# A change to a kernel

A Trainium2 kernel in raw Bass for eight cores. Each change is traced through the code before it is run; then its result is given, and at the end why.

## The inputs

From the reference program:

~~~python
kernel_name = 'mk_sandwich_d1_jaxref_1024_84814b'
def setup_inputs(seed: int = 0):
    np.random.seed(seed)
    _w = jnp.asarray
    def _L0_attn_setup():
        import jax, jax.numpy as jnp
        import numpy as np
        HIDDEN = 1024
        HEADS = 16
        HEAD_DIM = HIDDEN // HEADS
        SCALE = HEAD_DIM ** (-0.5)
        EPS = 1e-06
        key = jax.random.key(seed)
        k1, k2, k3, k4, k5 = jax.random.split(key, 5)
        B, S = (2, 2048)
        std = HIDDEN ** (-0.5)
        return {'x': jax.random.normal(k1, (B, S, HIDDEN), dtype=jnp.float32), 'Wq': jax.random.normal(k2, (HIDDEN, HIDDEN), dtype=jnp.float32) * std, 'Wk': jax.random.normal(k3, (HIDDEN, HIDDEN), dtype=jnp.float32) * std, 'Wv': jax.random.normal(k4, (HIDDEN, HIDDEN), dtype=jnp.float32) * std, 'Wo': jax.random.normal(k5, (HIDDEN, HIDDEN), dtype=jnp.float32) * std}
    _L0_attn_in = _L0_attn_setup()
    def _L0_ffn_setup():
        import jax, jax.numpy as jnp
        import numpy as np
        D_IN, D_HID = (1024, 4096)
        def _ternary(key, shape):
            return jax.random.randint(key, shape, -1, 2).astype(jnp.float32)
        def _tlin(x, w, s):
            return jnp.einsum('bsi,oi->bso', x, w) * s
        key = jax.random.key(seed)
        ks = jax.random.split(key, 12)
        inv = lambda fan: 1.0 / np.sqrt(fan).astype(np.float32)
        return {'x': jax.random.normal(ks[0], (4, 2048, D_IN), dtype=jnp.float32), 'w1_w': _ternary(ks[1], (D_HID, D_IN)), 'w1_s': jax.random.uniform(ks[2], (D_HID,), dtype=jnp.float32) * inv(D_IN), 'w2_w': _ternary(ks[3], (D_HID, D_IN)), 'w2_s': jax.random.uniform(ks[4], (D_HID,), dtype=jnp.float32) * inv(D_IN), 'h1_w': _ternary(ks[5], (D_HID, D_HID)), 'h1_s': jax.random.uniform(ks[6], (D_HID,), dtype=jnp.float32) * inv(D_HID), 'h2_w': _ternary(ks[7], (D_HID, D_HID)), 'h2_s': jax.random.uniform(ks[8], (D_HID,), dtype=jnp.float32) * inv(D_HID), 'w3_w': _ternary(ks[9], (D_IN, D_HID)), 'w3_s': jax.random.uniform(ks[10], (D_IN,), dtype=jnp.float32) * inv(D_HID)}
    _L0_ffn_in = _L0_ffn_setup()
    _d = {
        "L0_attn_x": _L0_attn_in["x"],
        "L0_attn_Wq": _L0_attn_in["Wq"],
        "L0_attn_Wk": _L0_attn_in["Wk"],
        "L0_attn_Wv": _L0_attn_in["Wv"],
        "L0_attn_Wo": _L0_attn_in["Wo"],
        "L0_ffn_w1_w": _L0_ffn_in["w1_w"],
        "L0_ffn_w1_s": _L0_ffn_in["w1_s"],
        "L0_ffn_w2_w": _L0_ffn_in["w2_w"],
        "L0_ffn_w2_s": _L0_ffn_in["w2_s"],
        "L0_ffn_h1_w": _L0_ffn_in["h1_w"],
        "L0_ffn_h1_s": _L0_ffn_in["h1_s"],
        "L0_ffn_h2_w": _L0_ffn_in["h2_w"],
        "L0_ffn_h2_s": _L0_ffn_in["h2_s"],
        "L0_ffn_w3_w": _L0_ffn_in["w3_w"],
        "L0_ffn_w3_s": _L0_ffn_in["w3_s"],
    }
    _x0 = _d["L0_attn_x"]
    _d["L0_attn_x"] = jax.random.normal(jax.random.fold_in(jax.random.key(seed), 1), (2, 8192, 1024), dtype=_x0.dtype)
    del _x0
    return _d
~~~

## The kernel

This version passes the check below. Parts that the changes do not touch are left out, as marked.

~~~python
import numpy as np
from contextlib import ExitStack
import concourse.bass as bass
import concourse.mybir as mybir
from concourse.bass_utils import run_bass_kernel_spmd
F32 = mybir.dt.float32
BF16 = mybir.dt.bfloat16
AF = mybir.ActivationFunctionType
ALU = mybir.AluOpType
D, NH, DH, NCD, DHID, NCH = 1024, 16, 64, 8, 4096, 32
S_ALL, T_OWN = 8192, 2048
QT = 512
NQT = T_OWN // QT
BLK = 512
NBLK = S_ALL // BLK
NKC = S_ALL // 128
CK = 1024
NCK = S_ALL // CK
EPS_LN = 1e-5
EPS_ATT = 1e-6
ATT_SCALE = DH ** -0.5
INV_SQRT2 = 0.7071067811865476
WO0, W12_0, H1_0, H2_0, W3_0, NWB = 0, 2, 18, 50, 82, 90
ENGS = ("pe", "act", "dve", "sy", "gp")
class Item:
    def __init__(self, cost, fn, blk=None, last=False):
        self.w, self.fn, self.blk, self.last = cost, fn, blk, last
class Builder:
    def __init__(self):
        self.nc = bass.Bass("TRN2", target_bir_lowering=False)
        self.ctx = ExitStack()
        self.streams = {e: [] for e in ENGS}
        self.sems, self.cnt = {}, {}
        self.waited = {e: {} for e in ENGS}
    def sem(self, name):
        self.sems[name] = self.ctx.enter_context(self.nc.semaphore(name))
        self.cnt[name] = 0
        return name
    def emit(self, eng, fn, waits=(), inc=None, n=1):
        need = {}
        for s, v in waits:
            if v > self.waited[eng].get(s, 0):
                need[s] = max(v, need.get(s, 0))
        self.waited[eng].update(need)
        wl = [(self.sems[s], v) for s, v in need.items()]
        if inc is None:
            inc = eng
        self.cnt[inc] += n
        h = self.sems[inc]
        def closure(e, fn=fn, wl=wl, h=h, n=n):
            for hw, v in wl:
                e.wait_ge(hw, v)
            fn(e).then_inc(h, n)
        self.streams[eng].append(closure)
        return (inc, self.cnt[inc])
    def dma(self, eng, dst, src, sem, waits=()):
        return self.emit(eng, lambda e: e.dma_start(dst, src), waits, inc=sem, n=16)
    def act(self, out, in_, func, waits, **more):
        return self.emit("act", lambda e: e.activation(out, in_, func, **more), waits)
    def now(self, *engs):
        return [(s, self.cnt[s]) for s in engs if self.cnt[s] > 0]
    def put_off(self, ticks, fn):
        if ticks:
            self.steps.append((self.ticks + ticks, fn))
        else:
            fn()
    def tick(self):
        self.ticks += 1
        due = [fn for t, fn in self.steps if t <= self.ticks]
        self.steps = [(t, fn) for t, fn in self.steps if t > self.ticks]
        for fn in due:
            fn()
    def place(self, name, cols, dtype, off_kb, parts=128):
        off = int(off_kb * 1024)
        t = self.nc.alloc_sbuf_tensor_at(name, [parts, cols], dtype, offset=self.base + off)
        return t
    def tensors(self):
        nc = self.nc
        def din(n, s):
            return nc.dram_tensor(n, s, F32, kind="ExternalInput").ap()
        self.xT = din("xT", [NBLK, 128, NCD * BLK])
        self.xr = din("xr", [NKC, 128, D])
        self.wqkv = {n: din(n, [128, NCD * D]) for n in ("wq", "wk", "wv")}
        self.wb = din("wb", [NWB, 128, 4096])
        self.s1, self.s2 = din("s1", [128, NCH]), din("s2", [128, NCH])
        self.hs1, self.hs2 = din("hs1", [128, NCH]), din("hs2", [128, NCH])
        self.s3 = din("s3", [128, NCD])
        self.ident = din("ident", [128, 128])
        self.out = nc.dram_tensor("out", [NQT, NCD, 128, QT], F32, kind="ExternalOutput").ap()
        self.K_sc = nc.dram_tensor("K_sc", [NCD, 128, S_ALL], BF16).ap()
        self.V_sc = nc.dram_tensor("V_sc", [NCD, 128, S_ALL], BF16).ap()
        self.Q_sc = nc.dram_tensor("Q_sc", [NQT, NCD, 128, QT], BF16).ap()
        self.y1_sc = nc.dram_tensor("y1_sc", [NQT, NCD, 128, QT], F32).ap()
        self.slab = self.ctx.enter_context(nc.sbuf_tensor("slab", [128, 207 * 1024], mybir.dt.uint8))
        self.base = nc.sbuf_base - 207 * 1024
        P = self.place
        o = 0.0
        self.wtil = [P(f"wtil{i}", 2048, BF16, o + 4 * i) for i in range(3)]
        o += 12
        self.acc = [P(f"acc{i}", 1024, F32, o + 4 * i) for i in range(2)]
        o += 8
        self.rhi, self.rlo = P("rhi", 1024, BF16, o), P("rlo", 1024, BF16, o + 2)
        o += 4
        self.otmp, self.rec = P("otmp", 512, F32, o), P("rec", 512, F32, o + 2)
        o += 4
        self.obuf = P("obuf", NCD * QT, BF16, o)
        o += 8
        self.qring = [P(f"qring{i}", QT, BF16, o + i) for i in range(2)]
        o += 2
        small = o
        def sm(name, cols, dtype=F32):
            nonlocal small
            t = P(name, cols, dtype, small)
            small += -(-cols * (4 if dtype == F32 else 2) // 32) * 32 / 1024
            return t
        self.onesb = sm("onesb", 128, BF16)
        self.onesf = sm("onesf", 128)
        self.idt = sm("idt", 128)
        self.rk, self.rv = sm("rk", NKC), sm("rv", NKC)
        self.s1b, self.s2b = sm("s1b", NCH), sm("s2b", NCH)
        self.hs1b, self.hs2b = sm("hs1b", NCH), sm("hs2b", NCH)
        self.he1, self.he2 = sm("he1", NCH), sm("he2", NCH)
        self.hh1, self.hh2 = sm("hh1", NCH), sm("hh2", NCH)
        self.s3b = sm("s3b", 8)
        self.epsl = sm("epsl", 8)
        self.mva = sm("mva", 2 * NKC)
        self.bns = [sm(f"bns{i}", 12) for i in range(2)]
        self.dg = [sm(f"dg{i}", 128) for i in range(2)]
        o = 43.0
        assert small <= o, small
        b = o
        self.wf = {}
        self.wbf = {n: P(n + "b", NCD * D, BF16, b + 16 * i) for i, n in enumerate(("wq", "wk", "wv"))}
        self.xTb = [P(f"xTb{i}", NCD * BLK, BF16, b + 48 + 8 * i) for i in range(2)]
        self.xrb = [P(f"xrb{i}", D, F32, b + 64 + 4 * i) for i in range(2)]
        self.kblk = [P(f"kblk{i}", NCD * BLK, BF16, b + 72 + 8 * i) for i in range(2)]
        self.vblk = [P(f"vblk{i}", NCD * BLK, BF16, b + 88 + 8 * i) for i in range(2)]
        self.oacc = P("oacc", NCD * QT, F32, b + 104)
        self.rsacc = P("rsacc", NCD // 2 * 1024, F32, b + 120)
        self.rs64 = P("rs64", NCD // 2 * QT, F32, b + 136)
        self.q0 = P("q0", NCD * QT, BF16, b + 152)
        self.qst = [P("qst0", QT, BF16, b + 160), P("qst1", QT, BF16, b + 163)]
        self.Rb = [P("Rb0", QT, F32, b + 161), P("Rb1", QT, F32, 24)]
        self.stgB = P("stgB", NCD * D, F32, b + 88)
        self.stgA = P("stgA", NCD * D, F32, b + 120)
        self.io = [P(f"io{i}", QT, F32, b + 2 * i) for i in range(4)]
        self.y1b = P("y1b", NCD * QT, BF16, b + 8)
        self.ln2 = P("ln2", NCD * QT, BF16, b + 8)
        self.wring = [P(f"wring{i}", 4096, BF16, b + 16 + 8 * i) for i in range(3)]
        self.tmp = [P(f"tmp{i}", QT, F32, b + 40 + 2 * i) for i in range(4)]
        self.asq = P("asq", NCD * 2 * QT, BF16, b + 48)
        self.y1 = P("y1", NCD * QT, F32, b + 48)
        self.kring = [P(f"kring{i}", CK, BF16, b + 64 + 2 * i) for i in range(4)]
        self.fb1 = P("fb1", NCH * QT, BF16, b + 72)
        self.fb2 = P("fb2", NCH * QT, BF16, b + 104)
        self.f = P("f", NCD * QT, BF16, b + 104)
        self.fsq = P("fsq", NCD * QT, BF16, b + 112)
        self.tmp += [P(f"tmp{i}", QT, F32, b + 136 + 2 * (i - 4)) for i in (4, 5)]
        self.y1sq = [P(f"y1sq{i}", QT, BF16, b + (140 + i if i < 4 else 156 + i)) for i in range(NCD)]
        self.vring = [P(f"vring{i}", CK, BF16, b + 144 + 2 * i) for i in range(4)]
        self.lnm = [P(f"lnm{i}", QT, F32, b + 152 + 2 * i) for i in range(2)]
        self.lnr = [P(f"lnr{i}", QT, F32, b + 156 + 2 * i) for i in range(2)]
        self.rsx = P("rsx", QT, F32, b + 154)
        self.xs = [P(f"xs{i}", QT, F32, b + (64 if i < 4 else 136) + 2 * i) for i in range(NCD)]
        self.qst8 = [P(f"qst8_{i}", QT, BF16, 12 + i) for i in range(8)]
        ps = lambda n, c: self.ctx.enter_context(nc.psum_tensor(n, [128, c], F32))
        self.psS = ps("psS", 2048)
        self.psO = ps("psO", 512)
        self.psF = [ps(f"psF{i}", 512) for i in range(3)]
    def semaphores(self):
        names = ["pe", "act", "dve", "gp", "ld_c", "ld_wf0", "ld_wf1", "ld_wf2", "ld_wf3", "ld_wv0", "ld_wv1", "ld_wv2",
                 "ld_wv3", "ld_wq0", "ld_wq1", "ld_wq2", "ld_wq3",
                 "ld_x0", "ld_x1", "ld_r0", "ld_r1", "ld_w0", "ld_w1", "ld_w2",
                 "ld_k0", "ld_k1", "ld_k2", "ld_k3", "ld_v0", "ld_v1", "ld_v2", "ld_v3", "ld_q0", "ld_q1",
                 "ld_i0", "ld_i1", "ld_i2", "ld_i3", "st_k0", "st_k1", "st_v0", "st_v1", "st_q0", "st_q1", "st_q2", "st_q3", "st_q4", "st_q5", "st_q6", "st_q7", "st_y",
                 "st_o0", "st_o1", "st_o2", "st_o3"]
        for s in names:
            self.sem(s)
    def bank(self):
        i = self.fq.pop(0)
        return i, self.f_free[i]
    def give(self, i, waits):
        self.f_free[i] = list(waits)
        self.fq.append(i)
    def tslot(self):
        i = self.tn % 6
        self.tn += 1
        return i, self.t_free[i]
    def start(self):
        E = self.emit
        self.fq, self.f_free = [0, 1, 2], [[], [], []]
        E("gp", lambda e: e.memset(self.onesb[:], 1.0))
        E("gp", lambda e: e.memset(self.onesf[:], 1.0))
        self.ones_ok = [E("gp", lambda e: e.memset(self.epsl[:], EPS_LN))]
        self.xfree = [[], []]
        self.load_x(0)
        toks = {}
        quarter = [slice(i * 2 * D, (i + 1) * 2 * D) for i in range(4)]
        toks["wk"] = [self.dma("sy", self.stgA[:, sl], self.wqkv["wk"][:, sl], f"ld_wf{i}")
                      for i, sl in enumerate(quarter)]
        self.rfree = [[], []]
# ... lines 202 to 206 left out
        for src, dst in ((self.s1, self.s1b), (self.s2, self.s2b), (self.hs1, self.hs1b),
                         (self.hs2, self.hs2b), (self.ident, self.idt)):
# ... lines 209 to 241 left out
    def fold(self, stg, dst, toks, slot):
# ... lines 243 to 252 left out
        for g in range(4):
            sums = bass.AP(self.psS, o + g * 256, [[2048, 128], [0, NCD], [1, 256]])
            cols = lambda t, g=g: bass.AP(t, g * 256, [[NCD * D, 128], [D, NCD], [1, 256]])
            toks.append(self.emit("dve", lambda e, sums=sums, cols=cols: e.scalar_tensor_tensor(
                cols(dst), sums, -1.0 / D, cols(stg), ALU.mult, ALU.add), [last]))
        self.s_free[slot] = [toks[-1]]
        return toks
    def load_x(self, b, waits=()):
        p = b % 2
        src = self.xT[b if b < NBLK else b - NBLK + 2]
        self.xtok[b] = self.dma("gp", self.xTb[p][:], src, f"ld_x{p}", self.xfree[p] + list(waits))
    def load_r(self, t):
        p = t % 2
        self.xr_tok[t] = self.dma("sy", self.xrb[p][:], self.xr[t], f"ld_r{p}", self.rfree[p])
    def stats_tile(self, t):
        p = t % 2
        E = self.emit
        for h in range(2):
            E("dve", lambda e, h=h: e.bn_stats(self.bns[p][:, h * 6:h * 6 + 6],
                                               self.xrb[p][:, h * 512:h * 512 + 512]), [self.xr_tok[t]])
        self.rfree[p] = self.now("dve")
        if t + 2 < NKC:
            self.load_r(t + 2)
        self.var_ok = E("dve", lambda e: e.bn_aggr(self.mva[:, 2 * t:2 * t + 2], self.bns[p][:, 0:12]),
                        self.now("dve"))
    def stats_rows(self, t0, t1):
        var = bass.AP(self.mva, 2 * t0 + 1, [[2 * NKC, 128], [2, t1 - t0]])
        a = self.act(self.rv[:, t0:t1], var, AF.Ln, [self.var_ok] + self.ones_ok, bias=self.epsl[:, 0:1])
        a = self.act(self.rv[:, t0:t1], self.rv[:, t0:t1], AF.Exp, [a], scale=-0.5)
        d = self.emit("dve", lambda e: e.tensor_scalar_mul(self.rk[:, t0:t1], self.rv[:, t0:t1], ATT_SCALE), [a])
        for t in range(t0, t1):
            self.r_ok[t] = [a, d]
    def proj_items(self, pos):
        E = self.emit
# ... lines 287 to 292 left out
            def mm(e):
                for ic in range(NCD):
                    i = e.matmul(self.psF[bk][:], self.wbf["wk"][:, ic * D + oc * 128: ic * D + oc * 128 + 128],
                                 x[:, ic * BLK:(ic + 1) * BLK], start=(ic == 0), stop=(ic == NCD - 1))
                return i
# ... lines 298 to 312 left out
            def mm(e):
                for ic in range(NCD):
                    i = e.matmul(self.psF[bk][:], x[:, ic * BLK + tk * 128: ic * BLK + tk * 128 + 128],
                                 self.wbf["wv"][:, ic * D + oh * 512: ic * D + oh * 512 + 512],
                                 start=(ic == 0), stop=(ic == NCD - 1))
                return i
# ... lines 319 to 332 left out
        def r_diag(j):
            tg = b * 4 + j
            i = j % 2
            rst[j] = E("dve", lambda e: e.tensor_scalar_mul(self.dg[i][:], self.idt[:], self.rv[:, tg:tg + 1]),
                       self.c_ok + self.r_ok[tg] + self.dg_free[i])
        def r_mm(j, fw):
            i, bk = j % 2, rst["bk"]
            t = E("pe", lambda e: e.matmul(self.psF[bk][:, j * 128:(j + 1) * 128], self.onesf[:], self.dg[i][:],
                                           start=True, stop=True), [rst[j]] + self.ones_ok + fw)
            self.dg_free[i] = [t]
            return t
        def r_a():
            r_diag(0)
            r_diag(1)
        def r_b():
            rst["bk"], fw = self.bank()
            r_mm(0, fw)
            r_mm(1, fw)
            r_diag(2)
            r_diag(3)
        def r_c():
            r_mm(2, [])
            t = r_mm(3, [])
            a = self.act(Rb[:], self.psF[rst["bk"]][:], AF.Copy, [t] + self.rb_free[pos % 2])
            self.give(rst["bk"], [a])
            self.rb_ok[pos % 2] = [a]
        def q_item(oc):
            bk, fw = self.bank()
            def mm(e):
                for ic in range(NCD):
                    i = e.matmul(self.psF[bk][:], self.wbf["wq"][:, ic * D + oc * 128: ic * D + oc * 128 + 128],
                                 x[:, ic * BLK:(ic + 1) * BLK], start=(ic == 0), stop=(ic == NCD - 1))
                return i
# ... lines 366 to 381 left out
        if pos < NBLK:
            for oc in range(NCD):
                items.append(Item(8, lambda oc=oc: k_item(oc)))
            for tk in range(4):
                for oh in range(2):
                    items.append(Item(8, lambda tk=tk, oh=oh: v_item(tk, oh)))
        if pos < 2 or pos >= NBLK:
            items += [Item(0, r_a), Item(0, r_b), Item(0, r_c)]
            for oc in range(NCD):
                items.append(Item(8, lambda oc=oc: q_item(oc)))
        return items
    def x_done(self, b):
        self.xfree[b % 2] = self.now("pe")
        if b + 2 < NBLK + 2:
            self.load_x(b + 2)
    def att_batch(self, kt, koff, k_w, vt, voff, v_w, q_ap, q_w, kcg, first, last, add, done, evac=None,
                  rs=None):
        E = self.emit
        rs = rs or (first, last)
        w = self.wn % 3
        self.wn += 1
        sig = []
        for j in range(2):
            def mm(e, j=j):
                for h in range(2):
                    i = e.matmul(self.psS[:, j * 1024 + h * 512: j * 1024 + h * 512 + 512],
                                 kt[h * 64:h * 64 + 64, koff + j * 128: koff + j * 128 + 128],
                                 q_ap[h * 64:h * 64 + 64], start=True, stop=True)
                return i
            t = E("pe", mm, k_w + q_w + self.s_free[j])
            a = self.act(self.wtil[w][:, j * 1024:(j + 1) * 1024], self.psS[:, j * 1024:(j + 1) * 1024], AF.Sigmoid,
                         [t] + self.w_free[w] + self.r_ok[kcg + j], scale=self.rk[:, kcg + j:kcg + j + 1])
            self.s_free[j] = [a]
            sig.append(a)
        s_tok = t
        prev, self.pend = self.pend, None
        if prev is not None:
            prev()
        def pv():
            def mm(e):
                for j in range(2):
                    for h in range(2):
                        i = e.matmul(self.psO[h * 64:h * 64 + 64, :],
                                     vt[:, voff + j * 128 + h * 64: voff + j * 128 + h * 64 + 64],
                                     self.wtil[w][:, j * 1024 + h * 512: j * 1024 + h * 512 + 512],
                                     start=(first and j == 0), stop=(last and j == 1))
                    if add is None:
                        for h in range(2):
                            i = e.matmul(self.psF[bk][h * 64:h * 64 + 64, :], self.onesb[:, 0:64],
                                         self.wtil[w][:, j * 1024 + h * 512: j * 1024 + h * 512 + 512],
                                         start=(rs[0] and j == 0), stop=(rs[1] and j == 1))
                return i
            fw = []
            if add is None:
                if rs[0]:
                    self.rs_bank, fw = self.bank()
                bk = self.rs_bank
            t = E("pe", mm, [sig[1]] + v_w + (self.o_free if first else []) + fw)
            if evac is not None:
                evac(t)
            d = None
            if add is not None:
                d = add(self.wtil[w], sig)
            self.w_free[w] = [t] + ([d] if d else [])
            done(t, d)
        self.pend = pv
        return s_tok
    def att_close(self):
        prev, self.pend = self.pend, None
        if prev is not None:
            prev()
    def adds(self, dst, fresh):
        def add(wt, sig):
            E = self.emit
            if fresh:
                return E("dve", lambda e: e.tensor_tensor(dst, wt[:, 0:1024], wt[:, 1024:2048], ALU.add),
                         [sig[1]] + self.acc_w)
            d = E("dve", lambda e: e.tensor_tensor(dst, dst, wt[:, 0:1024], ALU.add), [sig[0]] + self.now("dve"))
            return E("dve", lambda e: e.tensor_tensor(dst, dst, wt[:, 1024:2048], ALU.add), [sig[1], d])
        return add
    def normalise(self, hp, sums, s_w, o_src, o_w, more=None):
        E = self.emit
        st = {}
        def high():
            st["a"] = self.act(self.rhi[:], sums, AF.Copy, s_w + self.rh_free)
        def low():
            st["d"] = E("dve", lambda e: e.tensor_tensor(self.rlo[:], sums, self.rhi[:], ALU.subtract),
                        [st["a"]] + self.rh_free)
            self.acc_w = [st["a"], st["d"]]
        def total():
            bk, fw = self.bank()
            def mm(e):
                for h in range(2):
                    for s, r in enumerate((self.rhi, self.rlo)):
                        i = e.matmul(self.psF[bk][h * 64:h * 64 + 64, :], self.onesb[:, 0:64],
                                     r[:, h * 512:h * 512 + 512], start=(s == 0), stop=(s == 1))
                return i
            t = E("pe", mm, [st["a"], st["d"]] + fw)
            self.rh_free = [t]
            if more is None:
                r = E("dve", lambda e: e.tensor_scalar_add(self.rec[:], self.psF[bk][:], EPS_ATT),
                      [t] + self.rec_free)
            else:
                r = E("dve", lambda e: e.scalar_tensor_tensor(self.rec[:], self.psF[bk][:], EPS_ATT, more,
                                                              ALU.add, ALU.add), [t] + self.rec_free)
            self.give(bk, [r])
            st["r"] = r
        def divide():
            r = E("dve", lambda e: e.reciprocal(self.rec[:], self.rec[:]), [st["r"]])
            r = E("dve", lambda e: e.tensor_mul(self.obuf[:, hp * QT:(hp + 1) * QT], o_src, self.rec[:]),
                  [r] + o_w + self.ob_free)
            self.rec_free = [r]
            self.otmp_free = [r]
            self.ob_ok = [r]
            self.n_norm += 1
        for k, fn in enumerate((high, low, total, divide)):
            self.put_off(k + 1, fn)
    def att0_block(self, b):
        E = self.emit
        p = b % 2
        end = b == NBLK - 1
        for hp in range(NCD):
            on_pe = hp % 2 == 1
            dst = (self.rs64[:, hp // 2 * QT:(hp // 2 + 1) * QT] if on_pe else
                   self.rsacc[:, hp // 2 * 1024:(hp // 2 + 1) * 1024])
            o = self.oacc[:, hp * QT:(hp + 1) * QT]
            def plus(s, ps, t):
                if b == 0:
                    return E("dve", lambda e: e.tensor_copy(s, ps[:]), [t] + self.acc_w)
                return E("dve", lambda e: e.tensor_tensor(s, s, ps[:], ALU.add), [t])
            def evac(t, hp=hp, dst=dst, on_pe=on_pe, o=o, plus=plus):
                if end:
                    finish(t, hp, dst, on_pe, o, plus)
                    return
                self.o_free = [plus(o, self.psO, t)]
                if on_pe:
                    self.give(self.rs_bank, [plus(dst, self.psF[self.rs_bank], t)])
                if hp == NCD - 1:
                    self.vfree[p] = [t, self.v_st[b]]
            def done(t, d, hp=hp):
                if d is not None:
                    self.rs_tok[hp] = [d]
            def finish(t, hp, dst, on_pe, o, plus):
                bk = self.rs_bank
                if not on_pe:
                    def mm(e):
                        for h in range(2):
                            for s, r in enumerate((self.rhi, self.rlo)):
                                i = e.matmul(self.psF[bk][h * 64:h * 64 + 64, :], self.onesb[:, 0:64],
                                             r[:, h * 512:h * 512 + 512], start=False, stop=(s == 1))
                        return i
                    t2 = E("pe", mm, self.hl_ok)
                    self.rh_free = [t2]
                d = plus(o, self.psO, t)
                self.o_free = [d]
                if on_pe:
                    r = E("dve", lambda e: e.scalar_tensor_tensor(self.rec[:], self.psF[bk][:], EPS_ATT, dst,
                                                                  ALU.add, ALU.add), [t] + self.rec_free)
                else:
                    r = E("dve", lambda e: e.tensor_scalar_add(self.rec[:], self.psF[bk][:], EPS_ATT),
                          [t2] + self.rec_free)
                self.give(bk, [r])
                r = E("dve", lambda e: e.reciprocal(self.rec[:], self.rec[:]), [r])
                r = E("dve", lambda e: e.tensor_mul(self.obuf[:, hp * QT:(hp + 1) * QT], o, self.rec[:]), [r, d])
                self.rec_free = [r]
                self.ob_ok = [r]
                self.n_norm += 1
            for g in range(2):
                if end and g == 0 and not on_pe:
                    a = self.act(self.rhi[:], dst, AF.Copy, self.rs_tok[hp] + self.rh_free)
                    d = E("dve", lambda e, dst=dst: e.tensor_tensor(self.rlo[:], dst, self.rhi[:], ALU.subtract),
                          [a] + self.rh_free)
                    self.hl_ok = [a, d]
                kc = b * 4 + g * 2
                add = None if on_pe or end else self.adds(dst, b == 0 and g == 0)
                t = self.att_batch(self.kblk[p], hp * BLK + g * 256, self.k_ok[b], self.vblk[p], hp * BLK + g * 256,
                                   self.v_ok[b], self.q0[:, hp * QT:(hp + 1) * QT], self.q0_ok, kc,
                                   g == 0, g == 1, add, done, evac if g == 1 else None,
                                   (g == 0, g == 1 and on_pe) if end else None)
                self.kfree[p] = [t, self.k_st[b]]
                yield
    def chunk_order(self):
        for q in range(1, NQT):
            for hp in range(NCD):
                for ck in range(NCK):
                    yield q, hp, ck
    def load_kv(self, kind):
        n = self.kvn[kind]
        if n >= len(self.chunks):
            return
        self.kvn[kind] += 1
        q, hp, ck = self.chunks[n]
        s = n % 4
        ring, src, free = ((self.kring, self.K_sc, self.kr_free) if kind == "k" else
                           (self.vring, self.V_sc, self.vr_free))
        st = self.k_st if kind == "k" else self.v_st
        b1 = (ck + 1) * CK // BLK - 1
        w = free[s] + [st[b1], st[b1 - 1]]
        self.kv_tok[kind, n] = self.dma("sy", ring[s][:], src[hp, :, ck * CK:(ck + 1) * CK], f"ld_{kind}{s}", w)
    def load_q(self, n):
        if n >= (NQT - 1) * NCD:
            return
        q, hp = 1 + n // NCD, n % NCD
        self.q_tok[n] = self.dma("sy", self.qring[n % 2][:], self.Q_sc[q, hp], f"ld_q{n % 2}",
                                 self.qr_free[n % 2] + sum(self.qst_free, []))
    def att_rest(self, n_pe):
        n = 0
        for c, (q, hp, ck) in enumerate(self.chunks):
            qn = (q - 1) * NCD + hp
            s = c % 4
            acc = self.acc[qn % 2]
            for g in range(4):
                kc = ck * 8 + g * 2
                first, last = kc == 0, kc == NKC - 2
                on_pe, n = n < n_pe, n + 1
                def done(t, d, c=c, s=s, g=g, last=last, hp=hp, acc=acc, qn=qn, close=(n == n_pe)):
                    if close:
                        a = self.act(self.rsx[:], self.psF[self.rs_bank][:], AF.Copy, [t])
                        self.give(self.rs_bank, [a])
                        self.rsx_ok = [a]
                    if g == 3:
                        self.vr_free[s] = [t]
                        self.load_kv("v")
                    if last:
                        a = self.act(self.otmp[:], self.psO[:], AF.Copy, [t] + self.otmp_free)
                        self.o_free = [a]
                        if qn == 0:
                            self.normalise(hp, acc[:], [d] + self.rsx_ok, self.otmp[:], [a], self.rsx[:])
                        else:
                            self.normalise(hp, acc[:], [d], self.otmp[:], [a])
                t = self.att_batch(self.kring[s], g * 256, [self.kv_tok["k", c]], self.vring[s], g * 256,
                                   [self.kv_tok["v", c]], self.qring[qn % 2][:], [self.q_tok[qn]], kc,
                                   first, last, None if on_pe else self.adds(acc[:], first or n == n_pe + 1), done,
                                   None, (first, n == n_pe))
                if g == 3:
                    self.kr_free[s] = [t]
                    self.load_kv("k")
                if last:
                    self.qr_free[qn % 2] = [t]
                    self.load_q(qn + 2)
                yield
    def load_w(self):
        if not self.w_order or not self.w_slots:
            return
        blk = self.w_order.pop(0)
        s = self.w_slots.pop(0)
        t = self.dma("gp", self.wring[s][:], self.wb[blk[1]], f"ld_w{s}", self.wr_free[s])
        self.w_at[blk] = (s, t)
    def w_use(self, blk):
        s, t = self.w_at[blk]
        return self.wring[s], [t]
    def w_done(self, blk):
        s, _ = self.w_at.pop(blk)
        self.wr_free[s] = self.now("pe")
        self.w_slots.append(s)
        self.load_w()
    def ln_items(self, a_of, sq_of, ready, k, lag, load):
        E = self.emit
        def sums():
            b0, w0 = self.bank()
            b1, w1 = self.bank()
            def mm(src, bk):
                def fn(e):
                    for c in range(NCD):
                        i = e.matmul(self.psF[bk][:], self.onesb[:], src(c), start=(c == 0), stop=(c == NCD - 1))
                    return i
                return fn
# ... lines 649 to 651 left out
            m, r = self.lnm[k], self.lnr[k]
            self.ln_ok[k] = None
            st = {}
            def small():
                d = E("dve", lambda e: e.tensor_scalar_mul(m[:], self.psF[b0][:], 1.0 / D), [t0] + self.mr_free[k])
                self.give(b0, [d])
                d = E("dve", lambda e: e.tensor_mul(r[:], m[:], m[:]), [d])
                d = E("dve", lambda e: e.scalar_tensor_tensor(r[:], self.psF[b1][:], 1.0 / D, r[:],
                                                              ALU.mult, ALU.subtract), [t1, d])
                self.give(b1, [d])
                st["d"] = d
            def rstd():
                a = self.act(r[:], r[:], AF.Ln, [st["d"]], bias=self.epsl[:, 0:1])
                a = self.act(r[:], r[:], AF.Exp, [a], scale=-0.5)
                self.ln_ok[k] = [a, st["d"]]
# ... lines 667 to 669 left out
        def all_steps():
            while self.ln_ok[k] is None:
                self.tick()
        self.ln_ready[k] = all_steps
        return [Item(16, sums)]
    def chain_items(self, q):
        E = self.emit
        items = []
        A = lambda c: self.asq[:, c * 1024: c * 1024 + 512]
        SQ = lambda c: self.asq[:, c * 1024 + 512: c * 1024 + 1024]
        xt_of = {}
        end = q == NQT - 1
        lag = (1, 2) if q else (0, 0)
        xs = (lambda c: self.xs[c]) if end else (lambda c: self.io[c % 4])
        def load_all():
            for c in range(NCD):
                xt_of[c] = self.dma("sy", self.xs[c][:], self.xT[q, :, c * QT:(c + 1) * QT],
                                    f"ld_{'kv'[c // 4]}{c % 4}", self.kr_free[c % 4] + self.vr_free[c % 4])
        def load(c):
            if c < NCD and not end:
                i = c % 4
                xt_of[c] = self.dma("sy", self.io[i][:], self.xT[q, :, c * QT:(c + 1) * QT], f"ld_i{i}",
                                    self.io_free[i])
        def wo_item(oc):
            assert self.n_norm == NCD * (q + 1), (q, self.n_norm)
            blk = (q, WO0 + oc // 4)
            wt, ww = self.w_use(blk)
            bk, fw = self.bank()
            def mm(e):
                for ic in range(NCD):
                    i = e.matmul(self.psF[bk][:], wt[:, (oc % 4) * 1024 + ic * 128:(oc % 4) * 1024 + ic * 128 + 128],
                                 self.obuf[:, ic * QT:(ic + 1) * QT], start=(ic == 0), stop=(ic == NCD - 1))
                return i
            t = E("pe", mm, ww + self.ob_ok + fw)
            if oc == 0 and end:
                load_all()
            if oc % 4 == 3:
                self.w_done(blk)
            def out():
                a = self.act(A(oc), self.psF[bk][:], AF.Copy, [t] + self.asq_free)
                a = self.act(SQ(oc), self.psF[bk][:], AF.Square, [t])
                self.give(bk, [a])
                self.a_ok = [a]
# ... lines 713 to 718 left out
        def y_item(c):
# ... lines 720 to 732 left out
            load(c + 4)
            self.y_st = d if end else self.dma("sy", self.y1_sc[q, c], y, "st_y", [d])
            def copies():
                a = self.act(self.y1b[:, c * QT:(c + 1) * QT], y, AF.Copy, [d] + self.w12_pe)
                a = self.act(self.y1sq[c][:], y, AF.Square, [d])
                self.y_ok[c] = [a]
# ... lines 739 to 743 left out
        def all_y():
            while len(self.y_ok) < NCD:
                self.tick()
            return self.y_ok[NCD - 1]
        items += self.ln_items(lambda c: self.y1b[:, c * QT:(c + 1) * QT],
                               lambda c: self.y1sq[c][:], all_y, 0, lag, lambda: None)
        def l_item(c):
            if c == 0:
# ... lines 752 to 766 left out
    def w12_items(self, q):
        E = self.emit
        def item(oc):
            blk = (q, W12_0 + oc // 2)
            wt, ww = self.w_use(blk)
            off = (oc % 2) * 2048
            bks = [self.bank(), self.bank()]
            toks = []
            for k in range(2):
                def mm(e, k=k):
                    for ic in range(NCD):
                        i = e.matmul(self.psF[bks[k][0]][:],
                                     wt[:, off + k * 1024 + ic * 128: off + k * 1024 + ic * 128 + 128],
                                     self.ln2[:, ic * QT:(ic + 1) * QT], start=(ic == 0), stop=(ic == NCD - 1))
                    return i
# ... lines 782 to 800 left out
    def h_items(self, q, which):
        E = self.emit
        base, src, dst, he, hh = ((H1_0, self.fb1, self.fb2, self.he1, self.hh1) if which == 1 else
                                  (H2_0, self.fb2, self.fb1, self.he2, self.hh2))
        items = []
        st = {}
        def item(oc, part):
            blk = (q, base + oc)
            wt, ww = self.w_use(blk)
            if part == 0:
                st["bk"], st["fw"] = self.bank()
            bk = st["bk"]
            rdy = (self.fb1_tok if which == 1 else self.fb2_tok)[part * 8 + 7]
            def mm(e):
                for ic in range(part * 8, part * 8 + 8):
                    i = e.matmul(self.psF[bk][:], wt[:, ic * 128:(ic + 1) * 128], src[:, ic * QT:(ic + 1) * QT],
                                 start=(ic == 0), stop=(ic == NCH - 1))
                return i
# ... lines 819 to 823 left out
            def erf():
                s, sw = self.tslot()
                a = self.act(self.tmp[s][:], self.psF[bk][:], AF.Erf, [t] + sw, scale=he[:, oc:oc + 1])
                hold["s"], hold["a"] = s, a
            def product():
                s, (u, uw) = hold["s"], self.tslot()
                d = E("dve", lambda e: e.scalar_tensor_tensor(self.tmp[u][:], self.tmp[s][:], 1.0, self.psF[bk][:],
                                                              ALU.add, ALU.mult), [hold["a"]] + uw)
                self.t_free[s] = [d]
                self.give(bk, [d])
                hold["u"], hold["d"] = u, d
            def scaled():
                u = hold["u"]
                w = self.fin_w if which == 1 else []
                a = self.act(dst[:, oc * QT:(oc + 1) * QT], self.tmp[u][:], AF.Copy, [hold["d"]] + w,
                             scale=hh[:, oc:oc + 1])
                self.t_free[u] = [a]
                (self.fb2_tok if which == 1 else self.fb1_tok)[oc] = [a]
# ... lines 842 to 847 left out
    def w3_items(self, q):
        E = self.emit
        items = []
        st = {}
        def item(oc, part):
            blk = (q, W3_0 + oc)
            wt, ww = self.w_use(blk)
            if part == 0:
                st["bk"], st["fw"] = self.bank()
            bk = st["bk"]
            rdy = self.fb1_tok[part * 8 + 7]
            def mm(e):
                for ic in range(part * 8, part * 8 + 8):
                    i = e.matmul(self.psF[bk][:], wt[:, ic * 128:(ic + 1) * 128], self.fb1[:, ic * QT:(ic + 1) * QT],
                                 start=(ic == 0), stop=(ic == NCH - 1))
                return i
# ... lines 864 to 867 left out
            self.fb1_free = [t]
            self.f_ok = None
            def out():
                a = self.act(self.f[:, oc * QT:(oc + 1) * QT], self.psF[bk][:], AF.Copy, [t],
                             scale=self.s3b[:, oc:oc + 1])
                a = self.act(self.fsq[:, oc * QT:(oc + 1) * QT], self.psF[bk][:], AF.Square, [t],
                             scale=self.s3b[:, oc:oc + 1])
                self.give(bk, [a])
                self.f_ok = [a]
# ... lines 877 to 881 left out
    def final_items(self, q):
        E = self.emit
        F = lambda c: self.f[:, c * QT:(c + 1) * QT]
        yt_of = {}
        end = q == NQT - 1
        def load(c):
            if c < NCD and not end:
                yt_of[c] = self.dma("sy", self.io[c % 4][:], self.y1_sc[q, c], f"ld_i{c % 4}",
                                    self.io_free[c % 4] + self.y_all[q])
        items = self.ln_items(F, lambda c: self.fsq[:, c * QT:(c + 1) * QT], lambda: self.f_ok, 1, (0, 1),
                              lambda: [load(c) for c in range(4)])
        def item(c):
# ... lines 894 to 901 left out
            d = E("dve", lambda e: e.tensor_mul(tt[:], tt[:], self.lnr[1][:]), [d])
            y = self.y1[:, c * QT:(c + 1) * QT] if end else self.io[i][:]
            d = E("dve", lambda e: e.tensor_add(y, tt[:], y), [d] + ([] if end else [yt_of[c]]))
            self.t_free[ts] = [d]
            self.mr_free[1] = [d]
# ... lines 907 to 911 left out
    def merge(self, items, att, n):
        alike = not any(i.w for i in items)
        total = len(items) if alike else sum(i.w for i in items)
        done = made = 0
        for it in items:
            it.fn()
            done += 1 if alike else it.w
            while made < n * done // total:
                next(att)
                made += 1
            self.tick()
    def build(self):
        self.tensors()
        self.semaphores()
        self.xtok, self.k_ok, self.v_ok, self.k_st, self.v_st = {}, {}, {}, {}, {}
        self.r_ok = {}
        self.pend, self.steps, self.ticks = None, [], 0
        self.ln_ready = [None, None]
        self.wn = self.tn = self.idn = self.n_norm = 0
        self.s_free, self.w_free, self.o_free = [[], []], [[], [], []], []
        self.t_free = [[] for _ in range(6)]
        self.rh_free = self.rec_free = self.otmp_free = self.ob_free = []
        self.acc_w = []
        self.kfree, self.vfree = [[], []], [[], []]
        self.rb_ok, self.rb_free = [[], []], [[], []]
        self.qst_free = [[] for _ in range(8)]
        self.rs_tok = {}
        self.dg_free = [[], []]
        self.w_ok = {}
        self.start()
        self.acc_w = self.w_ok["wv"] + self.w_ok["wq"]
        spans = {b: (2, 4 * b + 8, 4 * b + 16) for b in range(2, 14, 2)}
        spans[1] = (1, 8, 16)
        todo = []
        for b in range(1, NBLK):
            items = self.proj_items(b)
            if b in spans:
                n, t0, t1 = spans[b]
                todo = [list(range(t0, t1))[i::n] for i in range(n)]
                todo = [list(x) for x in np.array_split(np.arange(t0, t1), n)]
                rows = (t0, t1)
            if todo:
                part = todo.pop(0)
                st = [Item(0, lambda t=int(t): self.stats_tile(t)) for t in part]
                if not todo:
                    st.append(Item(0, lambda r=rows: self.stats_rows(*r)))
                out = []
                for i, it in enumerate(items):
                    out.append(it)
                    lo, hi = i * len(st) // len(items), (i + 1) * len(st) // len(items)
                    out += st[lo:hi]
                items = out
            if b == NBLK - 1:
                kept = [self.proj_items(NBLK), self.proj_items(NBLK + 1)]
                for i, its in enumerate(kept):
                    for j in range(3):
                        items.insert(3 + 6 * i + 2 * j, its[j])
            self.merge(items, self.att0_block(b - 1), 16)
            if b == 14:
                self.chunks = list(self.chunk_order())
                self.kvn, self.kv_tok, self.q_tok = {"k": 0, "v": 0}, {}, {}
                self.kr_free = [self.rfree[0] + self.rfree[1] for _ in range(4)]
                self.vr_free = [list(self.w_ok["wq"]) for _ in range(4)]
                self.qr_free = [[], []]
                for _ in range(4):
                    self.load_kv("k")
                    self.load_kv("v")
                self.load_q(0)
                self.load_q(1)
        pd = self.now("pe")
        self.wr_free = [list(pd) for _ in range(3)]
        self.w_slots, self.w_at = [0, 1, 2], {}
        chain = [self.chain_items(q) for q in range(NQT)]
        last = [self.final_items(q) for q in range(NQT)]
        spans = []
        cur = []
        for q in range(NQT):
            cur += self.mix(self.w12_items(q), last[q - 1] if q else [], 2) + self.h_items(q, 1)
            h2, w3 = self.h_items(q, 2), self.w3_items(q)
            if q == NQT - 1:
                cur += h2 + w3 + last[q]
                break
            wo, ln_a, ys, ln_b, ls = self.parts(chain[q + 1])
            cur += h2[:92]
            spans.append(cur)
            for it in h2[100:] + w3[:24]:
                it.w = 3
            cur = h2[92:100] + wo[:4] + h2[100:104] + wo[4:] + h2[104:112] + ln_a
            cur += self.mix(h2[112:], ys, 2) + w3[:3] + ln_b + self.mix(w3[3:22], ls, 2) + w3[22:]
        spans.append(cur)
        order = []
        for it in chain[0] + sum(spans, []):
            if it.blk is not None and it.blk not in order:
                order.append(it.blk)
        self.w_order = order
        for _ in range(3):
            self.load_w()
        self.merge(kept[0][3:] + kept[1][3:], self.att0_block(NBLK - 1), 16)
        n_pe = 22
        att = self.att_rest(n_pe)
        for _ in range(2):
            next(att)
        p0 = self.now("pe", "act", "dve") + [self.k_st[NBLK - 1], self.k_st[NBLK - 2],
                                             self.v_st[NBLK - 1], self.v_st[NBLK - 2]] + sum(self.qst_free, [])
        self.asq_free = list(p0)
        self.t_free = [list(p0) for _ in range(6)]
        self.io_free = [list(p0) for _ in range(4)]
        self.mr_free = [list(p0), list(p0)]
        self.fb1_free, self.fin_w, self.w12_pe = list(p0), list(p0), list(p0)
        self.ln_ok = [[], []]
        self.y_all, self.fb1_tok, self.fb2_tok = {}, {}, {}
        self.acc_w = list(p0)
        wo, ln_a, ys, ln_b, ls = self.parts(chain[0])
        for part, n in ((wo, 4), (ln_a, 3), (ys, 5), (ln_b, 3), (ls, 5)):
            self.merge(part, att, n)
        per = NKC // 2 * NCD
        for i, part in enumerate(spans):
            self.merge(part, att, per - n_pe if i == 0 else per if i < 3 else 0)
            if i < 3:
                self.put_off(1, self.att_close)
        assert not self.steps
        self.fin = [(s, self.cnt[s]) for s in self.cnt if self.cnt[s] > 0]
    def parts(self, chain):
        return chain[:8], chain[8:9], chain[9:17], chain[17:18], chain[18:]
    def mix(self, main, side, lead):
        out = list(main[:lead])
        n, k = len(main) - lead, 0
        for i, it in enumerate(main[lead:]):
            out.append(it)
            while k < len(side) * (i + 1) // n:
                out.append(side[k])
                k += 1
        return out
    def realize(self):
        fin = [(self.sems[s], v) for s, v in self.fin]
        with self.nc.Block() as blk:
            @blk.tensor
            def _(t):
                for fn in self.streams["pe"]:
                    fn(t)
            @blk.scalar
            def _(s):
                for fn in self.streams["act"]:
                    fn(s)
            @blk.vector
            def _(v):
                for fn in self.streams["dve"]:
                    fn(v)
            @blk.sync
            def _(sy):
                for fn in self.streams["sy"]:
                    fn(sy)
                for h, v in fin:
                    sy.wait_ge(h, v)
            @blk.gpsimd
            def _(g):
                for fn in self.streams["gp"]:
                    fn(g)
        self.ctx.close()
        return self.nc
def build():
    b = Builder()
    b.build()
    return b.realize()
def lay_weights(inputs):
    f32 = lambda n: np.asarray(inputs[n], np.float32)
    def proj(W):
        return np.ascontiguousarray(W.T.reshape(NCD, 128, D).transpose(1, 0, 2).reshape(128, NCD * D))
    def blocks(W, nic, noc):
        return W.T.reshape(nic, 128, noc, 128).transpose(2, 1, 0, 3).reshape(noc, 128, nic * 128)
# ... lines 1082 to 1112 left out
def kernel(**inputs):
    nc = build()
    maps = lay_inputs(inputs)
    res = run_bass_kernel_spmd(nc, maps, core_ids=list(range(8)))
    out = np.empty((2, S_ALL, D), np.float32)
    for c in range(8):
        b, q = c // 4, c % 4
        o = np.asarray(res.results[c]["out"], np.float32)
        out[b, q * T_OWN:(q + 1) * T_OWN] = o.transpose(0, 3, 1, 2).reshape(T_OWN, D)
    return out
~~~

## The check

Each version is built for the chip and then run in the instruction-level simulator with its race detector on. The run must end, and the outputs must be finite and agree with the reference within bounds. A version can fail by a data race, a semaphore race, a deadlock, NaN or inf, wrong values, a read of memory that it has not written, or a refusal by the build. The simulator fills memory that was never written with NaN and refuses most reads of bytes that still belong to an earlier tile.

## Change 1, to the kernel above

~~~diff
--- before.py
+++ after.py
@@ -137,7 +137,8 @@
         self.vblk = [P(f"vblk{i}", NCD * BLK, BF16, b + 88 + 8 * i) for i in range(2)]
         self.oacc = P("oacc", NCD * QT, F32, b + 104)
         self.rsacc = P("rsacc", NCD // 2 * 1024, F32, b + 120)
-        self.rs64 = P("rs64", NCD // 2 * QT, F32, b + 136)
+        self.rs64 = P("rs64", NCD // 4 * QT, F32, b + 136)
+        self.rsgp = [P(f"rsgp{i}", 1024, F32, b + 144 + 4 * i) for i in range(2)]
         self.q0 = P("q0", NCD * QT, BF16, b + 152)
         self.qst = [P("qst0", QT, BF16, b + 160), P("qst1", QT, BF16, b + 163)]
         self.Rb = [P("Rb0", QT, F32, b + 161), P("Rb1", QT, F32, 24)]
@@ -450,9 +451,15 @@
         prev, self.pend = self.pend, None
         if prev is not None:
             prev()
-    def adds(self, dst, fresh):
+    def adds(self, dst, fresh, eng="dve"):
         def add(wt, sig):
             E = self.emit
+            if fresh and eng == "gp":
+                return E("gp", lambda e: e.tensor_tensor(dst, wt[:, 0:1024], wt[:, 1024:2048], ALU.add),
+                         [sig[1]] + self.acc_w)
+            if eng == "gp":
+                d = E("gp", lambda e: e.tensor_tensor(dst, dst, wt[:, 0:1024], ALU.add), [sig[0]] + self.now("gp"))
+                return E("gp", lambda e: e.tensor_tensor(dst, dst, wt[:, 1024:2048], ALU.add), [sig[1], d])
             if fresh:
                 return E("dve", lambda e: e.tensor_tensor(dst, wt[:, 0:1024], wt[:, 1024:2048], ALU.add),
                          [sig[1]] + self.acc_w)
@@ -501,9 +508,13 @@
         p = b % 2
         end = b == NBLK - 1
         for hp in range(NCD):
-            on_pe = hp % 2 == 1
-            dst = (self.rs64[:, hp // 2 * QT:(hp // 2 + 1) * QT] if on_pe else
-                   self.rsacc[:, hp // 2 * 1024:(hp // 2 + 1) * 1024])
+            on_pe = hp % 4 == 1
+            if on_pe:
+                dst = self.rs64[:, hp // 4 * QT:(hp // 4 + 1) * QT]
+            elif hp % 2:
+                dst = self.rsgp[hp // 4][:]
+            else:
+                dst = self.rsacc[:, hp // 2 * 1024:(hp // 2 + 1) * 1024]
             o = self.oacc[:, hp * QT:(hp + 1) * QT]
             def plus(s, ps, t):
                 if b == 0:
@@ -552,8 +563,12 @@
                     d = E("dve", lambda e, dst=dst: e.tensor_tensor(self.rlo[:], dst, self.rhi[:], ALU.subtract),
                           [a] + self.rh_free)
                     self.hl_ok = [a, d]
+                    if hp % 2:
+                        for i in range(2):
+                            self.vr_free[hp // 4 * 2 + i] = [a, d]
+                            self.load_kv("v")
                 kc = b * 4 + g * 2
-                add = None if on_pe or end else self.adds(dst, b == 0 and g == 0)
+                add = None if on_pe or end else self.adds(dst, b == 0 and g == 0, "gp" if hp % 2 else "dve")
                 t = self.att_batch(self.kblk[p], hp * BLK + g * 256, self.k_ok[b], self.vblk[p], hp * BLK + g * 256,
                                    self.v_ok[b], self.q0[:, hp * QT:(hp + 1) * QT], self.q0_ok, kc,
                                    g == 0, g == 1, add, done, evac if g == 1 else None,
@@ -975,7 +990,6 @@
                 self.qr_free = [[], []]
                 for _ in range(4):
                     self.load_kv("k")
-                    self.load_kv("v")
                 self.load_q(0)
                 self.load_q(1)
         pd = self.now("pe")
~~~

### Trace

**Step 1. The hunks.**
- Hunk 1 halves `rs64` to `NCD // 4 * QT` F32 at b+136. It adds `rsgp0` and `rsgp1`, 1024 F32 each, at b+144 and b+148.
- Hunk 2 gives `adds` an `eng` argument. With "gp" the two tensor_tensor adds go to GpSimd and use semaphore `gp`.
- Hunk 3 changes `on_pe` from `hp % 2 == 1` to `hp % 4 == 1`. `dst` becomes `rs64` for hp 1 and 5, `rsgp` for 3 and 7, and `rsacc` for even hp.
- Hunk 4, in the last block, frees two `vring` slots after hp 3 and two after hp 7, and issues the V loads there. It also passes "gp" to `adds` for odd hp.
- Hunk 5 removes `self.load_kv("v")` from the prefetch after b == 14.

**Step 2. Bytes of the new buffers.** `rs64` is 2·512·4 = 4 KiB, at b+136..140. `rsgp0` is b+144..148 and `rsgp1` b+148..152. `q0` starts at b+152. Indices: hp 1 and 5 give `hp // 4` = 0 and 1, which fits `rs64`; hp 3 and 7 give `rsgp[0]` and `rsgp[1]`. The overlaps are `stgA` (b+120..152) before and `vring` (b+144..152) after. `vring0` and `vring1` lie under `rsgp0`, `vring2` and `vring3` under `rsgp1`.

**Step 3. Is the first write of `rsgp` ordered after `stgA`?** The fresh add at b = 0, hp = 3, g = 0 waits `[sig[1]] + self.acc_w`, with `self.acc_w = self.w_ok["wv"] + self.w_ok["wq"]`. These are the tokens that already protect `rsacc` at b+120, in the same staging buffer. The fold is partly left out, but its printed part reads the staging in the emits that make such tokens. Closed for printed lines.

**Step 4. Are the GpSimd adds legal and ordered?** Operands are SBUF only: BF16 `wt` halves and an F32 `dst`. No PSUM is touched, which GpSimd could not reach. In the running case the first add waits `sig[0]` and `now("gp")`, and the second waits `sig[1]` and `d`. The read-modify-write chain on `dst` therefore carries a completion wait at each link. `w_free[w] = [t] + [d]` makes the next sigmoid into that `wtil` wait for GpSimd. Every increment of `gp` comes from one engine, so a wait value has one meaning.

**Step 5. Can the GpSimd queue deadlock?** `load_x` DMAs share this queue and now sit behind adds. Each add waits on sigmoids emitted earlier, and each `load_x` on PE work emitted earlier. All waits point backwards in emission order, so there is no cycle.

**Step 6. V loads.** `kvn["v"]` is 0 on entering block 15. At hp 3 the loop sets `vr_free[0]` and loads n = 0, then `vr_free[1]` and n = 1. At hp 7 it does slots 2 and 3. Each DMA waits `[a, d]`, where `a` is ACT's read of `rsgp` and `d` DVE's. `att_rest` uses `kv_tok["v", c]` only after block 15 has been traced. The removed call's four loads are all replaced.

**Step 7. PSUM banks in blocks 0..14.** For hp 3, `add` is not None, so no rs bank is taken, and `evac` skips the `give` since `on_pe` is false. The pairing holds.

**Step 8. Last block: when does `finish` run relative to the next hp's `rhi`?** `finish` is called from `pv`, which `att_batch` stores in `self.pend` and runs inside the *next* `att_batch`. The lines under `if end and g == 0 and not on_pe` run before `att_batch`. Not-on-PE heads are now 0, 2, 3, 4, 6, 7; earlier they were 0, 2, 4, 6, always followed by an on-PE head.

By hand, batches numbered 0..15:
- Batch 4 (hp 2, g 0): ACT writes `rhi` from `rsacc`; DVE computes `rlo` reading `rhi`; call the latter D2. Then S matmuls, sigmoids, `pv` of hp 1 and its finish.
- Batch 5 (hp 2, g 1): S matmuls, sigmoids, then `pv` of (hp 2, g 0).
- Batch 6 (hp 3, g 0): ACT writes `rhi` from `rsgp0` first. DVE rewrites `rlo`, and `hl_ok` becomes hp 3's. Only then does `att_batch` run hp 2's `finish`, whose matmuls read `rhi` and `rlo`.

Thus hp 2's denominator gets hp 3's earlier sums. The same happens for hp 3 with 4 and hp 6 with 7.

**Step 9. Is ACT's `rhi` write at hp 3 ordered after D2's read of `rhi`?** Its waits are `self.rs_tok[hp] + self.rh_free`. `rs_tok[3]` is a GpSimd add from block 14. `rh_free` is still hp 0's `t2`, emitted in batch 2, before D2. No direct wait on D2 exists.

Indirect order through PE: the last PE token ACT has taken from attention is batch 5's S matmul. PE work before that includes `pv` of (hp 1, g 1), which waits `sig[1]` and `v_w`, with no `o_free` as `first` is false. The `pv` of (hp 2, g 0) waits `o_free`, a DVE op after D2, but it follows batch 5's S matmuls on PE. `w_free` for batch 5 names the `pv` of batch 2, also older.

Through banks: taking each q item to return its bank at once, the queue is A, B, C at the start. q0 uses A, q1 B, `pv` 0 takes C, q2 A, finish 0 returns C, q3 B, `pv` 2 takes A, q4 C, finish 1 returns A, q5 B. B was last freed by q3, before D2. That gives no order either.

The q item's evacuation is left out. Its printed part is the matmul, and an ACT read of q6's result would add an order; nothing printed shows one. DVE and ACT are independent streams, so D2's read and ACT's overwrite of `rhi` are unordered on the printed lines.

**Step 10. The other pairs.** ACT at hp 4 waits `rh_free`, now hp 2's `t2`, which waited hp 3's `hl_ok`; that one is ordered. At hp 7, `rh_free` is hp 4's `t2`, older than hp 6's subtract. The hazard of step 9 repeats.

**Step 11. How large is the wrong value?** The substituted sums cover blocks 0..14, 7680 keys, of sigmoids that average near one half. Neighbouring head pairs have sums close to each other, so the quotient of hp 2, 3 and 6 may shift by only about a percent. All of it is finite. Whether this exceeds the bound is uncertain.

**Step 12. Weighing.** Layout, V loads and GpSimd ordering close. The last block reuses `rhi` and `rlo` with one finish still pending. This gives an unordered DVE read against an ACT write of `rhi`, met during the run, and wrong denominators, seen only when outputs are compared and perhaps within bounds. The forecast is a data race, with wrong values as the alternative should the unseen q evacuation supply the missing order.

Verdict before the run: it fails with a data race (chance of passing: 6 in 100).

### Result

The version failed with a data race.

~~~text
RaceCondition: Single-core race (core 0)
WRITE(rhi_48) without proper synchronization with prior op READ(rhi_48) which is DVE instruction #766, but this WRITE is only synchronized with DVE instructions through #764.
Prior Instruction I-35138 : DVE TensorTensor out=[dt.bfloat16@rlo_49_set:[[1024, 128], [1, 1024]]] in=[dt.float32@rsacc_87_set+1024:[[4096, 128], [1, 1024]], dt.bfloat16@rhi_48_set:[[1024, 128], [1, 1024]]] op=AluOpType.subtract  update:S[dve]++1
Current Instruction I-28194 : ACT Activation out=[dt.bfloat16@rhi_48_set:[[1024, 128], [1, 1024]]] in=[dt.float32@rsgp0_89_set:[[1024, 128], [1, 1024]], 0, 1, 0] func=ActivationFunctionType.Copy  update:S[act]++1
~~~

## Trying a fix

Step 9 found it: DVE #766 is head 2's subtract (`rsacc`+1024), the ACT write copies `rsgp0` into `rhi` for head 3, covered only through #764. `finish` must precede the next head's split, curing step 8's wrong operands too; g 1 supplies that for every pair.

~~~diff
--- before.py
+++ after.py
@@ -559,5 +559,5 @@
                 self.n_norm += 1
             for g in range(2):
-                if end and g == 0 and not on_pe:
+                if end and g == 1 and not on_pe:
                     a = self.act(self.rhi[:], dst, AF.Copy, self.rs_tok[hp] + self.rh_free)
                     d = E("dve", lambda e, dst=dst: e.tensor_tensor(self.rlo[:], dst, self.rhi[:], ALU.subtract),
~~~

At g 1 the preceding not-on-PE head's `finish` has been emitted, so `rh_free` names its `t2`, which waited on both halves of `hl_ok`. The current head's own `finish` comes one batch later and reads its own pair. `rs_tok` still names block 14's adds, because `done` receives no `d` here. All four V loads still precede `att_rest`, and every wait points backwards. The remaining risk is a later fault hidden by the early stop, for instance around the `vring` reuse. Chance of passing: 88 in 100.

The patched version passed the check.

The run confirms that the race on `rhi` is gone and that the outputs stay within bounds; the patched version was not run on a chip. The patch cures the fault: each `finish` now reads its own head's `rhi` and `rlo`. The GpSimd adds stay. What it gives up is one batch of lead for the split, and for the V loads that follow it at hp 3 and 7. No other printed place needs mending.

## Why change 1 failed

The rule is that a write into a single buffer must be ordered after another engine's last read of the old data, by its own wait or through other waits, and so, with this kernel's tokens, must be emitted after that read. It comes from the code's waits and from the Trainium skill's overview: engines run in parallel and synchronise only through semaphores. Before the change an on-PE head stood between two users of `rhi`, so the earlier `finish` had renewed `rh_free`. A chip would be harmed, since hp 2, 3 and 6 get another head's sums even without overlap.

The trace in hindsight. The forecast of a data race was right, and steps 8 and 9 decided it. Step 2's list of overlaps is short: `xs4` to `xs7` also lie at b+144..152. Their loads in `load_all` wait for `vr_free`, so nothing follows from it. Step 9 left open whether q6's evacuation, in left-out lines of `q_item`, supplies an order; the message settles that it does not. Step 3 rested partly on the left-out lines of `fold` and `start`; the patched version keeps that access, and its run raised no objection. Step 8's second fault, another head's sums, is absent from the patched version. Step 11's size of about a percent is a guess, as no run compared those outputs. Step 10's repeat at hp 7 follows from the same waits but is not named by the message.

To carry over. When a change alters which loop trips use a shared single buffer whose consumer is deferred into the next trip, list the using trips in order. For each adjacent pair, check that the earlier trip's consumer is emitted before the next overwrite, and that the overwrite is ordered after that consumer's reads, by the renewed free token or through other waits.
